# Later fetch of the second batch row's input, with its layer-norm statistics pinned to program order on the Vector engine

A Trainium2 kernel in Tile, reviewed for correctness before it was run.

## The reference

~~~python
import numpy as np
import jax
import jax.numpy as jnp
def _softmax(x, axis=-1):
    return jax.nn.softmax(x, axis=axis)
def _gelu(x):
    return jax.nn.gelu(x, approximate=True)
def _silu(x):
    return jax.nn.silu(x)
def _sigmoid(x):
    return jax.nn.sigmoid(x)
def _layernorm(x, axis=-1, eps=1e-05):
    m = jnp.mean(x, axis=axis, keepdims=True)
    v = jnp.var(x, axis=axis, keepdims=True)
    return (x - m) / jnp.sqrt(v + eps)
def _scatter_add(tgt, idx, src, axis=0):
    return tgt.at[idx].add(src)
def _segment_sum(src, seg, n):
    return jax.ops.segment_sum(src, seg, n)
kernel_name = 'mk_hybrid_d1_jaxref_r4_891d67'
def setup_inputs(seed: int=0):
    np.random.seed(seed)
    _w = jnp.asarray
    def _L0_attn_a_setup():
        import jax, jax.numpy as jnp
        import numpy as np
        from math import log2, floor
        HEADS = 16
        DIM_HEAD = 64
        SCALE = DIM_HEAD ** (-0.5)
        def _get_slopes(heads):
            def pow2_slopes(n):
                start = 2 ** (-2 ** (-(log2(n) - 3)))
                return [start * start ** i for i in range(n)]
            if log2(heads).is_integer():
                return pow2_slopes(heads)
            c = 2 ** floor(log2(heads))
            return pow2_slopes(c) + pow2_slopes(2 * c)[0::2][:heads - c]
        key = jax.random.key(seed)
        k1, k2, k3 = jax.random.split(key, 3)
        b, n, dim = (2, 512, 256)
        inner = HEADS * DIM_HEAD
        x = jax.random.normal(k1, (b, n, dim), dtype=jnp.float32)
        w_qkv = jax.random.normal(k2, (dim, 3 * inner), dtype=jnp.float32) * dim ** (-0.5)
        w_out = jax.random.normal(k3, (inner, dim), dtype=jnp.float32) * inner ** (-0.5)
        b_out = jnp.zeros((dim,), dtype=jnp.float32)
        return {'x': x, 'w_qkv': w_qkv, 'w_out': w_out, 'b_out': b_out}
    _L0_attn_a_in = _L0_attn_a_setup()
    def _L0_attn_b_setup():
        import jax, jax.numpy as jnp
        import numpy as np
        INF_APPROX = 1e+30
        ROTARY_BASE = 10000.0
        D_HEAD = 128
        def _rope(x, base=ROTARY_BASE):
            _, length, _, width = x.shape
            half = width // 2
            positions = jnp.arange(length, dtype=x.dtype)
            dims = jnp.arange(half, dtype=x.dtype)
            ang_freqs = jnp.power(base, -dims / half)
            radians = positions[:, None] * ang_freqs[None, :]
            cos = jnp.cos(radians)[None, :, None, :]
            sin = jnp.sin(radians)[None, :, None, :]
            even, odd = jnp.split(x, 2, axis=-1)
            return jnp.concatenate([even * cos - odd * sin, even * sin + odd * cos], axis=-1)
        key = jax.random.key(seed)
        k1, k2, k3, k4, k5 = jax.random.split(key, 5)
        B, T, M, H, D = (2, 1024, 256, 8, 128)
        n_layer = 24
        x = jax.random.normal(k1, (B, T, M), dtype=jnp.float32)
        std_qkv = M ** (-0.5)
        std_o = (M * 2 * n_layer) ** (-0.5)
        w_aq = jnp.zeros((M, H, D), dtype=jnp.float32)
        w_ak = std_qkv * jax.random.normal(k3, (M, H, D), dtype=jnp.float32)
        w_av = std_qkv * jax.random.normal(k4, (M, H, D), dtype=jnp.float32)
        w_ao = std_o * jax.random.normal(k5, (H, D, M), dtype=jnp.float32)
        return {'x': x, 'w_aq': w_aq, 'w_ak': w_ak, 'w_av': w_av, 'w_ao': w_ao}
    _L0_attn_b_in = _L0_attn_b_setup()
    def _L0_ffn_setup():
        import jax, jax.numpy as jnp
        import numpy as np
        B, S, D = (2, 256, 256)
        E, K, I = (8, 2, 256)
        LIMIT = 7.0
        ALPHA = 1.702
        def _swiglu(t, limit):
            glu = jnp.minimum(t[..., ::2], limit)
            lin = jnp.clip(t[..., 1::2], -limit, limit)
            return glu * jax.nn.sigmoid(ALPHA * glu) * (lin + 1.0)
        key = jax.random.key(seed)
        k0, k1, k2, k3 = jax.random.split(key, 4)
        return {'x': jax.random.normal(k0, (B, S, D), jnp.float32), 'norm_w': jnp.ones((D,), jnp.float32), 'gate_w': jax.random.normal(k1, (E, D), jnp.float32) / np.sqrt(D).astype(np.float32), 'gate_b': jnp.zeros((E,), jnp.float32), 'mlp1_w': jax.random.normal(k2, (E, 2 * I, D), jnp.float32) / np.sqrt(D).astype(np.float32), 'mlp1_b': jnp.zeros((E, 2 * I), jnp.float32), 'mlp2_w': jax.random.normal(k3, (E, D, I), jnp.float32) / np.sqrt(I).astype(np.float32), 'mlp2_b': jnp.zeros((E, D), jnp.float32)}
    _L0_ffn_in = _L0_ffn_setup()
    _d = {'L0_attn_a_x': _L0_attn_a_in['x'], 'L0_attn_a_w_qkv': _L0_attn_a_in['w_qkv'], 'L0_attn_a_w_out': _L0_attn_a_in['w_out'], 'L0_attn_a_b_out': _L0_attn_a_in['b_out'], 'L0_attn_b_w_aq': _L0_attn_b_in['w_aq'], 'L0_attn_b_w_ak': _L0_attn_b_in['w_ak'], 'L0_attn_b_w_av': _L0_attn_b_in['w_av'], 'L0_attn_b_w_ao': _L0_attn_b_in['w_ao'], 'L0_ffn_norm_w': _L0_ffn_in['norm_w'], 'L0_ffn_gate_w': _L0_ffn_in['gate_w'], 'L0_ffn_gate_b': _L0_ffn_in['gate_b'], 'L0_ffn_mlp1_w': _L0_ffn_in['mlp1_w'], 'L0_ffn_mlp1_b': _L0_ffn_in['mlp1_b'], 'L0_ffn_mlp2_w': _L0_ffn_in['mlp2_w'], 'L0_ffn_mlp2_b': _L0_ffn_in['mlp2_b']}
    _x0 = _d['L0_attn_a_x']
    _d['L0_attn_a_x'] = jax.random.normal(jax.random.fold_in(jax.random.key(seed), 1), (8, 512, 256), dtype=_x0.dtype)
    del _x0
    return _d
def reference(L0_attn_a_x, L0_attn_a_w_qkv, L0_attn_a_w_out, L0_attn_a_b_out, L0_attn_b_w_aq, L0_attn_b_w_ak, L0_attn_b_w_av, L0_attn_b_w_ao, L0_ffn_norm_w, L0_ffn_gate_w, L0_ffn_gate_b, L0_ffn_mlp1_w, L0_ffn_mlp1_b, L0_ffn_mlp2_w, L0_ffn_mlp2_b):
    def _L0_attn_a_ref(x, w_qkv, w_out, b_out):
        import jax, jax.numpy as jnp
        import numpy as np
        from math import log2, floor
        HEADS = 16
        DIM_HEAD = 64
        SCALE = DIM_HEAD ** (-0.5)
        def _get_slopes(heads):
            def pow2_slopes(n):
                start = 2 ** (-2 ** (-(log2(n) - 3)))
                return [start * start ** i for i in range(n)]
            if log2(heads).is_integer():
                return pow2_slopes(heads)
            c = 2 ** floor(log2(heads))
            return pow2_slopes(c) + pow2_slopes(2 * c)[0::2][:heads - c]
        b, n, _ = x.shape
        qkv = x @ w_qkv
        q, k, v = jnp.split(qkv, 3, axis=-1)
        def to_heads(t):
            return t.reshape(b, n, HEADS, DIM_HEAD).transpose(0, 2, 1, 3)
        q, k, v = map(to_heads, (q, k, v))
        q = q * SCALE
        sim = jnp.einsum('bhid,bhjd->bhij', q, k)
        slopes = jnp.asarray(_get_slopes(HEADS), dtype=sim.dtype)[:, None, None]
        i = jnp.arange(n)
        rel = -jnp.abs(i[None, :] - i[:, None]).astype(sim.dtype)
        sim = sim + rel[None, :, :] * slopes
        causal = jnp.triu(jnp.ones((n, n), dtype=bool), 1)
        mask_value = -jnp.finfo(sim.dtype).max
        sim = jnp.where(causal, mask_value, sim)
        attn = jax.nn.softmax(sim, axis=-1)
        out = jnp.einsum('bhij,bhjd->bhid', attn, v)
        out = out.transpose(0, 2, 1, 3).reshape(b, n, HEADS * DIM_HEAD)
        return out @ w_out + b_out
    def _L0_attn_b_ref(x, w_aq, w_ak, w_av, w_ao):
        import jax, jax.numpy as jnp
        import numpy as np
        INF_APPROX = 1e+30
        ROTARY_BASE = 10000.0
        D_HEAD = 128
        def _rope(x, base=ROTARY_BASE):
            _, length, _, width = x.shape
            half = width // 2
            positions = jnp.arange(length, dtype=x.dtype)
            dims = jnp.arange(half, dtype=x.dtype)
            ang_freqs = jnp.power(base, -dims / half)
            radians = positions[:, None] * ang_freqs[None, :]
            cos = jnp.cos(radians)[None, :, None, :]
            sin = jnp.sin(radians)[None, :, None, :]
            even, odd = jnp.split(x, 2, axis=-1)
            return jnp.concatenate([even * cos - odd * sin, even * sin + odd * cos], axis=-1)
        B, T, M = x.shape
        q = jnp.einsum('btm,mhd->bthd', x, w_aq)
        k = jnp.einsum('btm,mhd->bthd', x, w_ak)
        v = jnp.einsum('btm,mhd->bthd', x, w_av)
        q = _rope(q)
        k = _rope(k)
        s = jnp.einsum('bihd,bjhd->bhij', q, k) / D_HEAD
        i = jnp.arange(T)[:, None]
        j = jnp.arange(T)[None, :]
        mask = (i < j).astype(x.dtype)[None, None, :, :]
        s = s - jnp.asarray(INF_APPROX, x.dtype) * mask
        p = jax.nn.softmax(s, axis=-1)
        o = jnp.einsum('bhij,bjhd->bihd', p, v)
        r = jnp.einsum('bihd,hdm->bim', o, w_ao)
        return r
    def _L0_ffn_ref(x, norm_w, gate_w, gate_b, mlp1_w, mlp1_b, mlp2_w, mlp2_b):
        import jax, jax.numpy as jnp
        import numpy as np
        B, S, D = (2, 256, 256)
        E, K, I = (8, 2, 256)
        LIMIT = 7.0
        ALPHA = 1.702
        def _swiglu(t, limit):
            glu = jnp.minimum(t[..., ::2], limit)
            lin = jnp.clip(t[..., 1::2], -limit, limit)
            return glu * jax.nn.sigmoid(ALPHA * glu) * (lin + 1.0)
        eps = jnp.finfo(x.dtype).eps
        h = x * jax.lax.rsqrt(jnp.mean(x * x, axis=-1, keepdims=True) + eps) * norm_w
        flat = h.reshape(-1, D)
        logits = flat @ gate_w.T + gate_b
        vals, idx = jax.lax.top_k(logits, K)
        wts = jax.nn.softmax(vals, axis=-1)
        t1 = jnp.einsum('td,efd->tef', flat, mlp1_w) + mlp1_b
        act = _swiglu(t1, LIMIT)
        y = jnp.einsum('tei,edi->ted', act, mlp2_w) + mlp2_b
        sel = jnp.take_along_axis(y, idx[:, :, None], axis=1)
        out = jnp.sum(sel * wts[:, :, None], axis=1).reshape(x.shape)
        return x + out
    x = L0_attn_a_x
    x = x + _L0_attn_a_ref(_layernorm(x, axis=-1), L0_attn_a_w_qkv, L0_attn_a_w_out, L0_attn_a_b_out)
    x = x + _L0_ffn_ref(_layernorm(x, axis=-1), L0_ffn_norm_w, L0_ffn_gate_w, L0_ffn_gate_b, L0_ffn_mlp1_w, L0_ffn_mlp1_b, L0_ffn_mlp2_w, L0_ffn_mlp2_b)
    x = x + _L0_attn_b_ref(_layernorm(x, axis=-1), L0_attn_b_w_aq, L0_attn_b_w_ak, L0_attn_b_w_av, L0_attn_b_w_ao)
    x = x + _L0_ffn_ref(_layernorm(x, axis=-1), L0_ffn_norm_w, L0_ffn_gate_w, L0_ffn_gate_b, L0_ffn_mlp1_w, L0_ffn_mlp1_b, L0_ffn_mlp2_w, L0_ffn_mlp2_b)
    return x
_drawn_inputs = setup_inputs
def setup_inputs(seed=0):
    import zlib
    import numpy as np
    out = dict(_drawn_inputs(seed))
    spreads = {'L0_attn_a_b_out': (0.0, 0.1),
     'L0_attn_b_w_aq': (0.0, 0.8),
     'L0_ffn_norm_w': (1.0, 0.2),
     'L0_ffn_gate_b': (0.0, 0.1),
     'L0_ffn_mlp1_b': (0.0, 0.1),
     'L0_ffn_mlp2_b': (0.0, 0.1)}
    factors = {'L0_attn_b_w_ak': 8.0}
    for name, (base, spread) in spreads.items():
        noise = np.random.default_rng([zlib.crc32(name.encode()), seed]).standard_normal(out[name].shape)
        drawn = base * np.exp(spread * noise) if base else spread * noise
        out[name] = jnp.asarray(drawn.astype(out[name].dtype))
    for name, factor in factors.items():
        out[name] = (out[name] * factor).astype(out[name].dtype)
    return out
~~~

## The kernel before

This version passed the check below.

Parts that the change does not touch are left out, as marked.

~~~python
from contextlib import ExitStack
import numpy as np
import concourse.bass as bass
import concourse.tile as tile
from concourse import mybir
from concourse._compat import with_exitstack
from concourse.masks import make_identity
F32 = mybir.dt.float32
BF16 = mybir.dt.bfloat16
I32 = mybir.dt.int32
AF = mybir.ActivationFunctionType
ALU = mybir.AluOpType
AX = mybir.AxisListType
PSUM = bass.MemoryType.PSUM
DRAM = bass.MemoryType.DRAM
P = 128
NB, T, D = 8, 512, 256
NT = T // P
NC = D // P
INNER = 1024
HEADS_A, DA = 16, 64
HEADS_B, DB = 8, 128
NE, FI = 8, 256
LN_EPS = 1e-5
RMS_EPS = float(np.finfo(np.float32).eps)
LIMIT, ALPHA = 7.0, 1.702
BIG = 3.0e38
SLOPES = [2.0 ** (-0.5 * (i + 1)) for i in range(HEADS_A)]
S_OFF = {3: 0, 2: 512, 0: 896, 1: 1024}
S_BANKS = [(3,), (2, 0), (1,)]
P_OFF = {0: 0, 1: 512, 3: 896, 2: 1024}
P_BANKS = [(0,), (1, 3), (2,)]
PACKED = 1280
NQ = 8
HALF = NQ // 2
STAGES = [(0, 6), (6, NB)]
PAIRS = 2 * STAGES[0][1] * T
SPARE = NE * (P - 1)
FULL = -((SPARE - PAIRS) // P)
TOUCHED = (PAIRS + SPARE) // P
TOTAL = (2 * NB * T + SPARE) // P
BLOCKS = [FULL, TOTAL - FULL]
FIRST = [0, FULL]
REACH = [(0, TOUCHED), (FULL, TOTAL)]
PLANE = NB * T
LEAD = 4
ROWS = 4
DEPTH = 6
AHEAD = 3
W_COLS = NC * 2 * FI + FI // P * D
B_COLS = 2 * FI + D
S_LIMIT = float(1.0 / (1.0 + np.exp(-ALPHA * LIMIT)))
@with_exitstack
def layers(
    ctx: ExitStack,
    tc: tile.TileContext,
    x_in,
    a_qkv,
    a_out,
    a_bout,
    b_q,
    b_k,
    b_v,
    b_o,
    normw,
    gatew,
    gateb,
    w1,
    b1,
    w2,
    b2,
    alibi,
    mask,
    cos,
    sin,
    rank,
    out,
):
    nc = tc.nc
    ctx.enter_context(tc.manual_schedule(engines={mybir.EngineType.PE}))
    const = ctx.enter_context(tc.tile_pool(name="const", bufs=1))
    xpool = ctx.enter_context(tc.tile_pool(name="xpool", bufs=3))
    wpool = ctx.enter_context(tc.tile_pool(name="wpool", bufs=1))
    work = ctx.enter_context(tc.tile_pool(name="work", bufs=2))
    small = ctx.enter_context(tc.tile_pool(name="small", bufs=2))
    route = ctx.enter_context(tc.tile_pool(name="route", bufs=1))
    ps = ctx.enter_context(tc.tile_pool(name="ps", bufs=2, space=PSUM))
    dram = ctx.enter_context(tc.tile_pool(name="dram", bufs=1, space=DRAM))
    def load(pool, shape, src, name, tag=None):
        t = pool.tile(shape, F32, tag=tag or name, name=name)
        nc.sync.dma_start(out=t, in_=src)
        return t
    def by_rows(w):
        return w.rearrange("(c p) n -> p c n", p=P)
    def by_tokens(x):
        return x.rearrange("(t p) d -> p t d", p=P)
    def load_x(src, name):
        return load(xpool, [P, NT, D], by_tokens(src), name, "x")
    X = {0: xpool.tile([P, NT, D], F32, tag="x", name="x0")}
    for t in range(NT):
        (nc.sync, nc.scalar)[t % 2].dma_start(
            out=X[0][:, t, :], in_=x_in[0][t * P : (t + 1) * P, :]
        )
    mask_sb = cos_sb = None
    wq, wk = (wpool.tile([P, NC, INNER], F32, tag=tag, name=f"{tag}_a") for tag in ("wq", "wk"))
    def load_qk(first, end):
        for k, w in enumerate((wq, wk)):
            nc.sync.dma_start(
                out=w[:, :, first:end],
                in_=by_rows(a_qkv[:, k * INNER + first : k * INNER + end]),
            )
    load_qk(0, 2 * P)
    alibi_sb = load(const, [P, T], alibi, "alibi", "bias")
    load_qk(2 * P, INNER)
    bout_sb = load(const, [P, D], a_bout.partition_broadcast(P), "bout", "cos")
    wv = load(wpool, [P, NC, INNER], by_rows(a_qkv[:, 2 * INNER : 3 * INNER]), "wv_a", "wv")
    wo = load(wpool, [P, INNER // P, D], by_rows(a_out), "wo_a", "wo")
    normw_sb = load(const, [P, NC], normw, "normw")
    gatew_sb = load(const, [P, NC, NE], by_rows(gatew), "gatew")
    gateb_sb = load(const, [P, NE], gateb.partition_broadcast(P), "gateb")
    rank_sb = load(const, [P, NT, NE], rank, "rank")
    we_sb = const.tile([P, NE * W_COLS], F32, tag="we", name="we")
    be_sb = const.tile([P, NE * B_COLS], F32, tag="be", name="be")
    for e in range(NE):
        if e == NE // 2:
            X[1] = load_x(x_in[1], "x1")
        o = e * W_COLS
        mid = o + NC * 2 * FI
        nc.sync.dma_start(
            out=we_sb[:, o:mid].rearrange("p (c f) -> p c f", c=NC),
            in_=w1[:, e, :].rearrange("(c p) f -> p c f", p=P),
        )
        nc.sync.dma_start(
            out=we_sb[:, mid : o + W_COLS].rearrange("p (c d) -> p c d", c=FI // P),
            in_=w2[:, e, :].rearrange("(c p) d -> p c d", p=P),
        )
    sin_sb = load(const, [P, T], sin, "sin")
    ident = const.tile([P, P], F32, tag="ident", name="ident")
    make_identity(nc, ident)
    idle = ps.tile([P, P], F32, tag="ps", bufs=8, name="idle")
    for _ in range(24):
        nc.tensor.transpose(idle, ident, ident)
    mhalf = const.tile([P, NT], F32, tag="mhalf", name="mhalf")
    nc.vector.memset(mhalf, -0.5)
    half = const.tile([P, NT], F32, tag="half", name="half")
    nc.vector.memset(half, 0.5)
    gates_sb = const.tile([P, NC, P // NT], F32, tag="gates", name="gates")
    nc.vector.memset(gates_sb, 0.0)
    def iota(shape, pattern, name, multiplier=0, base=0, dtype=F32):
        t = const.tile(shape, dtype, tag=name, name=name)
        nc.gpsimd.iota(
            t,
            pattern=pattern,
            base=base,
            channel_multiplier=multiplier,
            allow_small_or_imprecise_dtypes=True,
        )
        return t
    lane = iota([P, P], [[1, P]], "lane", dtype=BF16)
    part = iota([P, 1], [[0, 1]], "part", 1)
    step_j = iota([P, TOTAL], [[1, TOTAL]], "step_j", dtype=BF16)
    step_p = iota([P, TOTAL], [[P, TOTAL]], "step_p")
    spare = iota([P, TOTAL], [[P, TOTAL]], "spare", 1, 4 * PLANE)
    tiles = iota([P, 2, NB * NT], [[32, 2], [1, NB * NT]], "tiles", 0, 64)
    before = const.tile([P, P], F32, tag="before", name="before")
    nc.vector.tensor_scalar(before, lane, part, None, ALU.is_gt)
    ones = const.tile([P, P], F32, tag="ones", name="ones")
    nc.vector.memset(ones, 1.0)
    def spread_biases():
        b1_sb = work.tile([P, NE * 4], F32, tag="kb", bufs=8, name="b1_p")
        nc.sync.dma_start(out=b1_sb, in_=b1.rearrange("p e m -> p (e m)"))
        b1_ps = ps.tile([NE * 4, P], F32, tag="ps", bufs=8, name="b1_ps")
        nc.tensor.transpose(b1_ps, b1_sb, ident)
        b1_rows = work.tile([NE * 4, P], F32, tag="kb", bufs=8, name="b1_rows")
        nc.vector.tensor_copy(b1_rows, b1_ps)
        b1_flat = dram.tile([NE * 4, P], F32, tag="b1_flat", name="b1_flat")
        nc.sync.dma_start(out=b1_flat, in_=b1_rows)
        for e in range(NE):
            o = e * B_COLS
            nc.sync.dma_start(
                out=be_sb[:, o : o + 2 * FI],
                in_=b1_flat[4 * e : 4 * e + 4, :].rearrange("m k -> (m k)").partition_broadcast(P),
            )
            nc.sync.dma_start(
                out=be_sb[:, o + 2 * FI : o + B_COLS], in_=b2[e].partition_broadcast(P)
            )
    def fold_norm():
        for c in range(NC):
            nc.gpsimd.tensor_scalar(
                gates_sb[:, c, 0:NE], gatew_sb[:, c, :], normw_sb[:, c : c + 1], 1.0, ALU.mult, ALU.mult
            )
        for e in range(NE):
            for c in range(NC):
                w = we_sb[:, e * W_COLS + c * 2 * FI : e * W_COLS + (c + 1) * 2 * FI]
                nc.gpsimd.tensor_scalar(w, w, normw_sb[:, c : c + 1], 1.0, ALU.mult, ALU.mult)
            w = be_sb[:, e * B_COLS + FI : e * B_COLS + 2 * FI]
            nc.gpsimd.tensor_scalar(w, w, 1.0, 1.0, ALU.add, ALU.mult)
    def ln_stats(b, key):
        st = small.tile([P, NT, 6], F32, tag="st", name=f"st_{key}_{b}")
        mv = small.tile([P, NT, 2], F32, tag="mv", name=f"mv_{key}_{b}")
        for t in range(NT):
            nc.vector.bn_stats(out=st[:, t, :], in_=X[b][:, t, :])
            nc.vector.bn_aggr(out=mv[:, t, :], in_=st[:, t, :])
        rs = small.tile([P, NT], F32, tag="rs", name=f"rs_{key}_{b}")
        nc.gpsimd.tensor_scalar(rs, mv[:, :, 1], LN_EPS, 1.0, ALU.add, ALU.mult)
        nc.gpsimd.tensor_tensor(rs, rs, mhalf, ALU.pow)
        return mv, rs
    def normed(b, t, mv, rs, key):
        xn = work.tile([P, D], F32, tag="kb", bufs=8, name=f"xn_{key}_{b}_{t}")
        made = nc.vector.tensor_scalar(
            xn, X[b][:, t, :], mv[:, t, 0:1], rs[:, t : t + 1], ALU.subtract, ALU.mult
        )
        tc.keep_in_program_order(made)
        return xn
    def transposed_banks(b, key):
        return [
            ps.tile([P, T], F32, tag="ps", bufs=8, name=f"xtp_{key}_{b}_{c}") for c in range(NC)
        ]
    def transpose_in(banks, t, src):
        for c in range(NC):
            nc.tensor.transpose(
                banks[c][:, t * P : (t + 1) * P], src[:, c * P : (c + 1) * P], ident
            )
    class Attention:
        def __init__(self, kind):
            self.kind = kind
            self.nh = 2 if kind == "a" else 1
            self.xn, self.xT, self.V, self.O = {}, {}, {}, {}
            self.qk, self.S, self.PT, self.add = {}, {}, {}, {}
        def norm(self, b):
            self.xn[b] = ln_stats(b, self.kind)
        def apply(self, b):
            kind = self.kind
            mv, rs = self.xn[b]
            self.xn[b] = []
            for t in range(NT):
                self.xn[b].append(normed(b, t, mv, rs, kind))
                if kind == "a":
                    nc.gpsimd.tensor_tensor(X[b][:, t, :], X[b][:, t, :], bout_sb, ALU.add)
        def turn_norm(self, b):
            banks = transposed_banks(b, self.kind)
            for t, xn in enumerate(self.xn.pop(b)):
                transpose_in(banks, t, xn)
            self.xT[b] = work.tile([P, NC, T], F32, tag="xT", name=f"xT_{self.kind}_{b}")
            nc.vector.tensor_copy(self.xT[b][:, 0, :], banks[0])
            nc.scalar.copy(self.xT[b][:, 1, :], banks[1])
        def values(self, b, q, u):
            key = f"{self.kind}_{b}_{q}"
            if u == 0:
                self.V[b, q] = work.tile([P, NT, 2 * P], F32, tag="V", name=f"V_{key}")
            vp = ps.tile([P, 2, 2 * P], F32, tag="ps", bufs=8, name=f"vp_{key}_{u}")
            for k in range(2):
                t = 2 * u + k
                for c in range(NC):
                    nc.tensor.matmul(
                        vp[:, k, :],
                        lhsT=self.xT[b][:, c, t * P : (t + 1) * P],
                        rhs=wv[:, c, q * 2 * P : (q + 1) * 2 * P],
                        start=(c == 0),
                        stop=(c == NC - 1),
                    )
            nc.scalar.copy(self.V[b, q][:, 2 * u : 2 * u + 2, :], vp)
        def project(self, b, g, j):
            kind = self.kind
            key = f"{kind}_{b}_{g}"
            if j == 0:
                self.qk[b, g] = work.tile([P, 2, T], F32, tag="qk", name=f"qk_{key}")
            qk = self.qk[b, g]
            w = (wq, wk)[j]
            pp = ps.tile([P, T], F32, tag="ps", bufs=8, name=f"pp_{key}_{j}")
            for c in range(NC):
                nc.tensor.matmul(
                    pp,
                    lhsT=w[:, c, g * P : (g + 1) * P],
                    rhs=self.xT[b][:, c, :],
                    start=(c == 0),
                    stop=(c == NC - 1),
                )
            if kind == "b":
                h = DB // 2
                rot = work.tile([P, T], F32, tag="tmp", bufs=3, name=f"rot_{key}_{j}")
# ... lines 282 to 289 left out
        def scores(self, b, g, n):
# ... lines 291 to 293 left out
            if n == 0:
                rows = []
                for i in range(nh):
                    rows.append(
                        (
                            work.tile([P, PACKED], F32, tag="S", bufs=4, name=f"S_{key}_{i}"),
                            small.tile([P, NT], F32, tag="nm", bufs=4, name=f"nm_{key}_{i}"),
                            small.tile([P, NT], F32, tag="sum", bufs=4, name=f"sum_{key}_{i}"),
# ... lines 302 to 304 left out
                if kind == "a":
                    add = []
                    for i in range(nh):
                        a = work.tile([P, T], F32, tag="tmp", bufs=3, name=f"ali_{key}_{i}")
# ... lines 309 to 318 left out
            sp = [
                ps.tile([P, T], F32, tag="ps", bufs=8, name=f"sp_{key}_{n}_{i}")
# ... lines 321 to 356 left out
            if n == len(S_BANKS) - 1:
                del self.qk[b, g], self.add[b, g]
                for S, nm, sums in self.S[b, g]:
                    nc.vector.reciprocal(sums, sums)
                    for it in (3, 2, 0, 1):
                        s = S[:, S_OFF[it] : S_OFF[it] + (it + 1) * P]
                        mine = it == 3 or (b, g) == (NB - 1, NQ - 1)
                        eng = nc.vector if mine else nc.gpsimd
                        eng.tensor_scalar(s, s, sums[:, it : it + 1], 1.0, ALU.mult, ALU.mult)
        def turn(self, b, g, i, n):
            key = f"{self.kind}_{b}_{g}_{i}"
            S = self.S[b, g][i][0]
            if n == 0:
                self.PT[b, g, i] = work.tile([P, PACKED], F32, tag="PT", name=f"PT_{key}")
            bank = P_BANKS[n]
            base = P_OFF[bank[0]]
            tp = ps.tile([P, T], F32, tag="ps", bufs=8, name=f"tp_{key}_{n}")
# ... lines 374 to 388 left out
        def average(self, b, g):
# ... lines 390 to 392 left out
            PT = [self.PT.pop((b, g, i)) for i in range(nh)]
            if g % HALF == 0:
                self.O[b] = work.tile(
# ... lines 396 to 398 left out
            op = ps.tile([P, T], F32, tag="ps", bufs=8, name=f"op_{key}")
# ... lines 400 to 414 left out
        def project_out(self, b, half, tiles):
            o = self.O[b]
            for t in tiles:
                yp = ps.tile([P, T], F32, tag="ps", bufs=8, name=f"yp_{self.kind}_{b}_{half}_{t}")
# ... lines 419 to 468 left out
    class Experts:
        def __init__(self, kind):
            self.kind = kind
            self.x_mid = dram.tile([NB, T, D], F32, tag=f"x_{kind}", name=f"x_mid_{kind}")
            self.h_all = dram.tile([NB * T, D], F32, tag=f"h_{kind}", name=f"h_all_{kind}")
            self.y_all = dram.tile([2 * PLANE + TOTAL * P, D], F32, tag=f"y_{kind}", name=f"y_{kind}")
# ... lines 475 to 479 left out
        def open_route(self):
            kind = self.kind
            n = NB * NT
            def tile_of(shape, tag, dtype=F32):
                return route.tile(shape, dtype, tag=tag, name=f"{tag}_{kind}")
            self.R = {
                "pick": [tile_of([P, n, NE], f"pick{k}", BF16) for k in range(2)],
                "w": [
                    route.tile([P, n], F32, tag=f"wt{k}_{kind}", name=f"wt{k}_{kind}")
# ... lines 489 to 504 left out
        def norm(self, b):
            kind = self.kind
            mv, rs = ln_stats(b, kind)
            rs2 = small.tile([P, NT], F32, tag="rs2", name=f"rs2_{kind}_{b}")
            nc.gpsimd.tensor_tensor(rs2, rs, rs, ALU.mult)
            nc.gpsimd.tensor_tensor(rs2, rs2, mv[:, :, 1], ALU.mult)
            nc.gpsimd.tensor_scalar(rs2, rs2, RMS_EPS, 1.0, ALU.add, ALU.mult)
            back = small.tile([P, NT], F32, tag="back", name=f"back_{kind}_{b}")
            nc.gpsimd.tensor_tensor(back, rs2, half, ALU.pow)
            nc.gpsimd.tensor_tensor(rs2, rs2, mhalf, ALU.pow)
            nc.gpsimd.tensor_tensor(rs2, rs2, rs, ALU.mult)
            self.hn[b] = mv, rs2, back
        def apply(self, b):
            kind = self.kind
            mv, rs2, back = self.hn[b]
            self.hn[b] = []
            for t in range(NT):
                x = X[b][:, t, :]
                hn = work.tile([P, D], F32, tag="kb", bufs=8, name=f"hn_{kind}_{b}_{t}")
                made = nc.vector.tensor_scalar(
                    hn, x, mv[:, t, 0:1], rs2[:, t : t + 1], ALU.subtract, ALU.mult
                )
                tc.keep_in_program_order(made)
                made = nc.vector.scalar_tensor_tensor(
                    x, hn, back[:, t : t + 1], x, ALU.mult, ALU.add
                )
                tc.keep_in_program_order(made)
                row = b * T + t * P
                nc.sync.dma_start(out=self.h_all[row : row + P, :], in_=hn)
                self.hn[b].append(hn)
            nc.sync.dma_start(out=by_tokens(self.x_mid[b]), in_=X.pop(b))
        def turn_norm(self, b):
# ... lines 537 to 539 left out
            h = work.tile([P, NC, T], F32, tag="xT", name=f"h_{self.kind}_{b}")
# ... lines 541 to 545 left out
        def gates(self, b):
# ... lines 547 to 550 left out
            lp = ps.tile([P, P], F32, tag="ps", bufs=8, name=f"lp_{kind}_{b}")
# ... lines 552 to 560 left out
            lgT = work.tile([P, P], F32, tag="kb", bufs=8, name=f"lgT_{kind}_{b}")
            nc.vector.tensor_copy(lgT, lp)
            self.h[b] = lgT
        def choose(self, b, among_blocks=False):
            kind = self.kind
            r, here = self.place(b)
            lp = ps.tile([P, NT, P // NT], F32, tag="ps", bufs=8, name=f"lt_{kind}_{b}")
            nc.tensor.transpose(lp, self.h.pop(b), ident)
            def t3(tag):
                return small.tile([P, NT, NE], F32, tag=tag, bufs=1, name=f"{tag}_{kind}_{b}")
            def t2(tag):
                return small.tile([P, NT], F32, tag=tag, name=f"{tag}_{kind}_{b}")
# ... lines 573 to 610 left out
        def count(self, b):
# ... lines 612 to 614 left out
            cp = ps.tile([P, 2, NT, NE], F32, tag="ps", bufs=8, name=f"cp_{kind}_{b}")
            for k, m in enumerate((before, ones)):
                nc.tensor.matmul(cp[:, k], lhsT=m, rhs=both, start=True, stop=True)
            place = small.tile([P, NT, NE], F32, tag="place", bufs=1, name=f"place_{kind}_{b}")
# ... lines 619 to 621 left out
            for k in range(2):
                o = small.tile([P, NT, NE], F32, tag="mine", bufs=1, name=f"mine_{kind}_{b}_{k}")
                nc.vector.tensor_tensor(o, r["pick"][k][:, here, :], place, ALU.mult)
                nc.vector.tensor_reduce(r["at"][:, k, here], o, AX.X, ALU.add)
        def rt(self, i, shape, tag, dtype=F32, kept=False):
            return route.tile(
# ... lines 628 to 665 left out
        def experts(self, i):
# ... lines 667 to 672 left out
            for j0 in range(0, nj, most):
                j1 = min(j0 + most, nj)
                wide = [P, j1 - j0, parts * NE]
                past = work.tile(wide, F32, tag="kb", bufs=8, name=f"past_{kind}_{i}_{j0}")
# ... lines 677 to 695 left out
        def slots(self, i, k):
# ... lines 697 to 701 left out
            own = work.tile([P, 3, n], F32, tag="kb", bufs=8, name=f"own_{kind}_{i}_{k}")
            for m, move in enumerate(self.moves):
                o = work.tile([P, n, NE], F32, tag="kb", bufs=8, name=f"of_{kind}_{i}_{k}_{m}")
# ... lines 705 to 714 left out
            number = work.tile([P, 2, n], I32, tag="kb", bufs=8, name=f"number_{kind}_{i}_{k}")
# ... lines 716 to 721 left out
        def pair(self, i, s):
# ... lines 723 to 727 left out
            for k in range(2):
                row = work.tile(
                    [P, NT, P], BF16, tag="kb", bufs=8, name=f"row_{kind}_{i}_{s}_{k}"
                )
                made = nc.vector.tensor_tensor(
                    row,
                    lane.unsqueeze(1).to_broadcast([P, NT, P]),
                    r["low"][:, k, here].unsqueeze(2).to_broadcast([P, NT, P]),
                    ALU.is_equal,
                )
                tc.keep_in_program_order(made)
                col = work.tile(
                    [P, 2, NT, nj], BF16, tag="kb", bufs=8, name=f"col_{kind}_{i}_{s}_{k}"
# ... lines 741 to 756 left out
        def invert(self, i, s):
            r, (j0, j1) = self.R, REACH[i]
            nj = j1 - j0
            tp = ps.tile([P, 2, nj], F32, tag="ps", bufs=8, name=f"inv_{self.kind}_{i}_{s}")
# ... lines 761 to 771 left out
        def tokens(self, i):
# ... lines 773 to 776 left out
            made = work.tile([P, 3, nj], F32, tag="kb", bufs=8, name=f"made_{self.kind}_{i}")
            row_f, free, token_f = (made[:, m, :] for m in range(3))
            nc.vector.tensor_scalar(row_f, mark, float(P), -64.0 * P, ALU.mult, ALU.add)
            nc.vector.tensor_tensor(row_f, row_f, place, ALU.add)
# ... lines 781 to 807 left out
        def gather(self, i, j):
            m = FIRST[i] + j
            if m % ROWS == 0:
                self.rows[m // ROWS] = work.tile(
# ... lines 812 to 819 left out
        def turn_rows(self, i, j):
# ... lines 821 to 823 left out
            tp = ps.tile([P, D], F32, tag="ps", bufs=8, name=f"gtp_{key}")
# ... lines 825 to 829 left out
            else:
                if m == AHEAD:
                    self.turned = work.tile([P, HALF * T // D, D], F32, tag="O", bufs=1, name=f"hT_{self.kind}")
                h = self.turned[:, m % (HALF * T // D), :]
            made = nc.scalar.copy(h, tp)
            tc.keep_in_program_order(made)
            self.hT[i, j] = h
        def at_block(self, i, j, which, engine, cols):
# ... lines 838 to 845 left out
        def first(self, i, j):
# ... lines 847 to 850 left out
            hp = ps.tile([P, 2 * FI], F32, tag="ps", bufs=8, name=f"hp_{key}")
# ... lines 852 to 859 left out
            u = work.tile([P, PACKED], F32, tag="S", bufs=4, name=f"u_{key}")
# ... lines 861 to 863 left out
            nc.vector.tensor_tensor(t, hp, be_sb[:, bass.DynSlice(bat, 2 * FI)], ALU.add)
            made = nc.scalar.activation(s, t[:, 0:FI], AF.Sigmoid, scale=ALPHA)
            tc.keep_in_program_order(made)
            nc.vector.tensor_scalar(lin, lin, 1.0 - LIMIT, 1.0 + LIMIT, ALU.max, ALU.min)
            nc.vector.scalar_tensor_tensor(g, t[:, 0:FI], LIMIT, lin, ALU.min, ALU.mult)
            nc.vector.scalar_tensor_tensor(a, s, S_LIMIT, g, ALU.min, ALU.mult)
            self.act[i, j] = a, wat, bat
        def turn_act(self, i, j):
            key = f"{self.kind}_{i}_{j}"
            a, wat, bat = self.act.pop((i, j))
            tp = ps.tile([P, FI], F32, tag="ps", bufs=8, name=f"atp_{key}")
# ... lines 875 to 878 left out
            if m % 2 == 0:
                self.aT = work.tile([P, 2, FI], F32, tag="tmp", bufs=3, name=f"aT_{key}")
            aT = self.aT[:, m % 2, :]
            made = nc.scalar.copy(aT, tp)
            tc.keep_in_program_order(made)
            self.act[i, j] = aT, wat, bat
        def second(self, i, j):
            key = f"{self.kind}_{i}_{j}"
            aT, wat, bat = self.act.pop((i, j))
            yp = ps.tile([P, D], F32, tag="ps", bufs=8, name=f"y2_{key}")
# ... lines 889 to 897 left out
            if m % ROWS == 0:
                self.ys = work.tile([P, ROWS, D], F32, tag="V", name=f"y_{key}")
            y = self.ys[:, m % ROWS, :]
            nc.vector.tensor_tensor(y, yp, be_sb[:, bass.DynSlice(bat + 2 * FI, D)], ALU.add)
            made = nc.gpsimd.indirect_dma_start(
                out=self.y_all,
                out_offset=bass.IndirectOffsetOnAxis(ap=self.R["row"][i][:, j : j + 1], axis=0),
# ... lines 905 to 907 left out
            group = f"rows_{self.kind}"
            tc.declare_no_dep(made.ins, group=group, reason="the rows of the slots differ")
            tc.add_to_no_dep_group(group, made.ins)
            if len(self.writes) >= TOUCHED:
                tc.declare_no_dep(
                    made.ins, group=f"reads_{self.kind}", reason="no rows of the first stage"
                )
            self.writes.append(made.ins)
        def run(self, aside):
            blocks = [(i, j) for i, n in enumerate(BLOCKS) for j in range(n)]
# ... lines 918 to 928 left out
        def fetch(self, b):
            X[b] = load_x(self.x_mid[b], f"xm_{self.kind}_{b}")
        def fetch_pair(self, b, tag):
            pair = wpool.tile([P, 2, NT, D], F32, tag=tag, name=f"xm_{self.kind}_{b}")
# ... lines 933 to 935 left out
        def read(self, engine, b, out, first, n):
            made = engine.dma_start(
                out=out, in_=self.y_all[first : first + n, :].rearrange("(t p) d -> p t d", p=P)
            )
            early = b < STAGES[0][1]
            writes = self.writes[0 : TOUCHED if early else TOTAL]
            for write in writes:
                tc.add_manual_dep(
                    made.ins,
                    write.name,
                    mybir.DependencyInfo(
# ... lines 947 to 950 left out
            if early:
                for write in self.writes[TOUCHED:]:
                    tc.declare_no_dep(made.ins, write, reason="no rows of the first stage")
                tc.add_to_no_dep_group(f"reads_{self.kind}", made.ins)
        def collect(self, b, tiles, tag, engines):
            m = b * NT + tiles[0]
            bufs = {"S": 4, "xT": 2, "PT": 2, "qk": 2, "tmp": 3}[tag]
            got = work.tile(
# ... lines 959 to 967 left out
        def add(self, b, tiles, shared=False):
            got = self.got[b, tiles[0]]
            for n, t in enumerate(tiles):
                m = b * NT + t
                xs = X[b][:, t, :]
                for k in range(2):
                    row, w = got[:, k, n, :], self.R["w"][k][:, m : m + 1]
                    if k and shared:
                        made = nc.scalar.mul(row, row, w)
                        tc.keep_in_program_order(made)
                        nc.gpsimd.tensor_tensor(xs, xs, row, ALU.add)
                        continue
                    made = nc.vector.scalar_tensor_tensor(xs, row, w, xs, ALU.mult, ALU.add)
                    tc.keep_in_program_order(made)
    def weights_b():
        nonlocal wq, wk, wv, wo, mask_sb, cos_sb
        wq = load(wpool, [P, NC, INNER], by_rows(b_q), "wq_b", "wq")
        wk = load(wpool, [P, NC, INNER], by_rows(b_k), "wk_b", "wk")
        cos_sb = load(const, [P, T], cos, "cos")
        mask_sb = load(const, [P, T], mask, "mask", "bias")
        wv = load(wpool, [P, NC, INNER], by_rows(b_v), "wv_b", "wv")
        wo = load(wpool, [P, INNER // P, D], by_rows(b_o), "wo_b", "wo")
    def layer(att, exp, more):
        todo, left = {}, []
        def put(b, g, k, piece):
            if b < NB:
                todo.setdefault((b, g, k), []).append(piece)
            else:
                left.append(piece)
        for (b, g, k), piece in more:
            put(b, g, k, piece)
        for b in range(NB):
            for q in range(NQ // 2):
                early = att.kind == "b" and q % 2 == 0 and (b, q) != (0, 0)
                for u in range(NT // 2):
                    n = b * NQ + 2 * q - (early and u == 0)
                    put(n // NQ, n % NQ, u + 1, lambda b=b, q=q, u=u: att.values(b, q, u))
            for k in range(2):
                tt = (2 * k, 2 * k + 1)
                put(b, 5, k + 1, lambda b=b, tt=tt: att.project_out(b, 0, tt))
            if b + 1 < NB:
                put(b, 5, 1, lambda b=b: att.norm(b + 1))
                put(b, 6, 1, lambda b=b: att.apply(b + 1))
                put(b, 6, 2, lambda b=b: att.turn_norm(b + 1))
        for b in range(NB):
            for k in range(2):
                tt = (2 * k, 2 * k + 1)
                put(b + 1, 1, k + 1, lambda b=b, tt=tt: att.project_out(b, 1, tt))
            put(b + 1, 1, 2, lambda b=b: exp.norm(b))
            put(b + 1, 2, 1, lambda b=b: exp.apply(b))
            put(b + 1, 3, 1, lambda b=b: exp.turn_norm(b))
            put(b + 1, 4, 1, lambda b=b: exp.gates(b))
            put(b + 1, 5, 1, lambda b=b: exp.choose(b, b + 1 == NB))
            put(b + 1, 6, 1, lambda b=b: exp.count(b))
        at = [(6, 6, 2), (6, 7, 1), (6, 7, 2), (7, 0, 1), (7, 1, 1), (7, 2, 1), (7, 3, 1)]
        at += [(7, 4, 1), (7, 5, 1), (7, 6, 1)]
        for key, piece in zip(at, exp.sorting(0), strict=True):
            put(*key, piece)
        steps = [(b, g) for b in range(NB) for g in range(NQ)]
        for n, cur in enumerate(steps):
            def extra(k, cur=cur):
                for piece in todo.get((*cur, k), ()):
                    piece()
            att.step(
                steps[n - 1] if n else None,
                cur,
                steps[n + 1] if n + 1 < len(steps) else None,
                extra,
            )
        last = steps[-1]
        def turn_last():
            for i in range(att.nh):
                for n in range(len(P_BANKS)):
                    att.turn(*last, i, n)
        return [turn_last, lambda: att.average(*last)] + left
    def flush(left, exp):
        turns = (0, 2, 2, 2, 3, 5, 8, 10, 12, 14)
        aside = {}
        for n, piece in zip(turns, left, strict=True):
            aside.setdefault(n, []).append(piece)
        for n, piece in zip((16, 18, 20, 22, 25, 28), exp.sorting(1), strict=True):
            aside[n] = [piece]
        return aside
    both_queues = (nc.sync, nc.sync)
    def fetch_a(b):
        X[b] = load_x(x_in[b], f"x{b}")
    att_a, exp_a = Attention("a"), Experts("f1")
    att_b, exp_b = Attention("b"), Experts("f2")
    done = TOUCHED + DEPTH
    att_a.norm(0)
    att_a.apply(0)
    att_a.turn_norm(0)
    att_a.project(0, 0, 0)
    att_a.project(0, 0, 1)
    more = [((0, 3, 1), spread_biases), ((1, 0, 1), fold_norm)]
    more += [((b, 1, 1), lambda b=b: fetch_a(b + 1)) for b in range(1, NB - 1)]
    aside = flush(layer(att_a, exp_a, more), exp_a)
    aside.setdefault(6, []).append(weights_b)
    aside[done] = [lambda: exp_a.fetch(0)]
    for k, tag in enumerate(("xT", "PT")):
        tt = (2 * k, 2 * k + 1)
        aside[done].append(lambda tt=tt, tag=tag: exp_a.collect(0, tt, tag, both_queues))
        aside[done + 3 + k] = [lambda tt=tt: exp_a.add(0, tt)]
    aside[done + 5] = [lambda: att_b.norm(0)]
    aside[done + 6] = [lambda: att_b.apply(0)]
    aside[done + 7] = [lambda: att_b.turn_norm(0)]
    for k in range(2):
        aside[TOTAL - 2 + k] = [lambda k=k: att_b.project(0, 0, k)]
        aside[TOTAL + 1 + k] = [lambda k=k: att_b.project(0, 1, k)]
    exp_a.run(aside)
    more = []
    for b in range(NB - 1):
        more.append(((b, 0, 1), lambda b=b: exp_a.fetch(b + 1)))
        for t in range(NT):
            more.append(((b, t, 1), lambda b=b, t=t: exp_a.collect(b + 1, (t,), "tmp", both_queues)))
            more.append(((b, t + 1, 1), lambda b=b, t=t: exp_a.add(b + 1, (t,))))
    aside = flush(layer(att_b, exp_b, more), exp_b)
    def store(b, tiles, engine):
        engine.dma_start(
            out=by_tokens(out[b])[:, tiles[0] : tiles[-1] + 1, :],
            in_=X[b][:, tiles[0] : tiles[-1] + 1, :],
        )
    for k, tag in enumerate(("wq", "wk", "wv", "wo")):
        aside.setdefault(24 + 6 * k, []).append(lambda k=k, tag=tag: exp_b.fetch_pair(2 * k, tag))
    halves = [(b, tt) for b in range(*STAGES[0]) for tt in ((0, 1), (2, 3))]
    for k, (b, tt) in enumerate(halves):
        n = done + 3 * k // 2
        tag = ("xT", "PT")[k % 2] if k not in (8, 9) else "qk"
        aside.setdefault(n, []).append(
            lambda b=b, tt=tt, tag=tag: exp_b.collect(b, tt, tag, both_queues)
        )
        aside.setdefault(n + 4, []).append(
            lambda b=b, tt=tt, n=n: exp_b.add(b, tt, n + 4 >= TOTAL - LEAD)
        )
        aside.setdefault(n + 6, []).append(lambda b=b, tt=tt: store(b, tt, nc.sync))
    end = TOTAL + DEPTH
    exp_b.run(aside)
    last = [(b, tt) for b in range(*STAGES[1]) for tt in ((0, 1), (2, 3))]
    for b, tt in last:
        exp_b.collect(b, tt, "S", (nc.sync, nc.scalar))
    for m in range(end, n + 7):
        for piece in aside.get(m, ()):
            piece()
    for k, (b, tt) in enumerate(last):
        exp_b.add(b, tt)
        store(b, tt, (nc.sync, nc.scalar)[k % 2])
def _tables():
    p = np.arange(P)[:, None]
    m = np.arange(T)[None, :] - (T - P)
    alibi = np.where(m <= p, (m - p).astype(np.float32), np.float32(-BIG)).astype(np.float32)
    mask = np.where(m <= p, np.float32(0.0), np.float32(-1e30)).astype(np.float32)
    half = DB // 2
    freq = np.power(
        np.float32(10000.0), -np.arange(half, dtype=np.float32) / np.float32(half)
    ).astype(np.float32)
    rad = (np.arange(T, dtype=np.float32)[None, :] * freq[:, None]).astype(np.float32)
    c, s = np.cos(rad).astype(np.float32), np.sin(rad).astype(np.float32)
    rank = np.broadcast_to((NE - np.arange(NE)).astype(np.float32), (P, NT, NE))
    return {
        "alibi": alibi,
        "mask": mask,
        "cos": np.concatenate([c, c]),
        "sin": np.concatenate([s, -s]),
        "rank": np.ascontiguousarray(rank),
    }
def kernel(**inputs):
    import concourse.bacc as bacc
    from concourse.bass_utils import run_bass_kernel_spmd
    i = {k: np.asarray(v) for k, v in inputs.items()}
    w1 = i["L0_ffn_mlp1_w"]
    w1 = np.concatenate([w1[:, 0::2, :], w1[:, 1::2, :]], axis=1).transpose(2, 0, 1)
    b1 = i["L0_ffn_mlp1_b"]
    b1 = np.concatenate([b1[:, 0::2], b1[:, 1::2]], axis=1)
    b1 = b1.reshape(NE, 4, P).transpose(2, 0, 1)
    arrays = {
        "x_in": i["L0_attn_a_x"],
        "a_qkv": i["L0_attn_a_w_qkv"],
        "a_out": i["L0_attn_a_w_out"],
# ... lines 1146 to 1161 left out
    for name, a in arrays.items():
        a = np.ascontiguousarray(a)
        given[f"{name}_dram"] = a
        args[name] = nc.dram_tensor(
            f"{name}_dram", a.shape, mybir.dt.from_np(a.dtype), kind="ExternalInput"
        ).ap()
    out = nc.dram_tensor("out_dram", (NB, T, D), F32, kind="ExternalOutput").ap()
# ... lines 1169 to 1173 left out
~~~

## The change

The load of `x_in[1]` leaves the start-up stream of expert weights and joins the other rows' fetches: `fetch_a(b + 1)` now runs for every `b` in `range(NB - 1)`, so row 1 is requested at step (0, 1, 1). The weights and the tables behind them can then arrive sooner. Because row 1 now arrives closer to its use, its `bn_stats` and `bn_aggr` instructions are kept in program order.

~~~diff
--- before.py
+++ after.py
@@ -121,10 +121,8 @@
     rank_sb = load(const, [P, NT, NE], rank, "rank")
     we_sb = const.tile([P, NE * W_COLS], F32, tag="we", name="we")
     be_sb = const.tile([P, NE * B_COLS], F32, tag="be", name="be")
     for e in range(NE):
-        if e == NE // 2:
-            X[1] = load_x(x_in[1], "x1")
         o = e * W_COLS
         mid = o + NC * 2 * FI
         nc.sync.dma_start(
             out=we_sb[:, o:mid].rearrange("p (c f) -> p c f", c=NC),
@@ -198,10 +196,15 @@
     def ln_stats(b, key):
         st = small.tile([P, NT, 6], F32, tag="st", name=f"st_{key}_{b}")
         mv = small.tile([P, NT, 2], F32, tag="mv", name=f"mv_{key}_{b}")
         for t in range(NT):
-            nc.vector.bn_stats(out=st[:, t, :], in_=X[b][:, t, :])
-            nc.vector.bn_aggr(out=mv[:, t, :], in_=st[:, t, :])
+            late = (key, b) == ("a", 1)
+            made = nc.vector.bn_stats(out=st[:, t, :], in_=X[b][:, t, :])
+            if late:
+                tc.keep_in_program_order(made)
+            made = nc.vector.bn_aggr(out=mv[:, t, :], in_=st[:, t, :])
+            if late:
+                tc.keep_in_program_order(made)
         rs = small.tile([P, NT], F32, tag="rs", name=f"rs_{key}_{b}")
         nc.gpsimd.tensor_scalar(rs, mv[:, :, 1], LN_EPS, 1.0, ALU.add, ALU.mult)
         nc.gpsimd.tensor_tensor(rs, rs, mhalf, ALU.pow)
         return mv, rs
@@ -1059,9 +1062,9 @@
     att_a.turn_norm(0)
     att_a.project(0, 0, 0)
     att_a.project(0, 0, 1)
     more = [((0, 3, 1), spread_biases), ((1, 0, 1), fold_norm)]
-    more += [((b, 1, 1), lambda b=b: fetch_a(b + 1)) for b in range(1, NB - 1)]
+    more += [((b, 1, 1), lambda b=b: fetch_a(b + 1)) for b in range(NB - 1)]
     aside = flush(layer(att_a, exp_a, more), exp_a)
     aside.setdefault(6, []).append(weights_b)
     aside[done] = [lambda: exp_a.fetch(0)]
     for k, tag in enumerate(("xT", "PT")):
~~~

## The check

The check is the build for the chip, then a run in the instruction-level simulator with its race detector on. The run must end, and the outputs must be finite and agree with the reference within bounds. The ways it can end:

A. it passes
B. a data race: two accesses to the same memory (SBUF, PSUM or DRAM) that nothing orders, a PSUM bank conflict among them
C. a semaphore race: a wait that different increments can meet, or an increment or clear that is not ordered with a wait and can change what the wait sees
D. deadlock or hang: instructions wait on each other for ever, whether the build finds the cycle, the simulator stops, or the run times out
E. NaN or inf turns up in an output or on the way
F. wrong values: finite, but they differ from the reference by more than the check allows
G. a read of memory that was never written or still holds another tile's data, or an access out of bounds
H. the build refuses the kernel: no space, an operand or instruction that the hardware rules do not allow, or a check of the builder such as low-precision accumulation
I. the chip stops the program with an error

## The review, before the run

**Does every reader of `X[1]` still follow its load?** The first reader is `att.norm(1)`, put at (0, 5, 1). Next comes `att.apply(1)` at (0, 6, 1), where `normed` and the `bout_sb` add use the tile. The new load is put at (0, 1, 1), four steps before `norm`. That `todo` entry is reached because layer b already hangs `exp_a.collect(1, (0,), ...)` on (0, 1, 1) through the same `att.step` and `extra`. There is no KeyError and no read before the write. The load-to-`bn_stats` dependency is an ordinary tile dependency, so its semaphore is generated.

**Is each row fetched exactly once?** `range(NB - 1)` gives b = 0..6, so rows 1 to 7 are fetched; row 0 is loaded by hand at the top. The removed block was the only other load of row 1. The name `x1` is produced once.

**Slots of tag `x`, bufs=3.**
- Row 0 lives until `X.pop(0)` in `exp.apply(0)` at (1, 2, 1).
- Row 1 is now written from (0, 1, 1), row 2 from (1, 1, 1), so three tiles are live at most.
- Row 3 at (2, 1, 1) takes row 0's slot, which is released by the `x_mid` store after (1, 2, 1).
- First-write order is still x0, x1, x2 and so on. Row 1 finds a free slot and waits for nothing.

**The kept instructions.** This is the place that deserves the least trust, because an in-order constraint can close a cycle through slots.
- The eight new kept Vector instructions write `st_a_1` and `mv_a_1`. Both tags have bufs=2 and only `st_a_0` and `mv_a_0` came before, so each finds its second slot unused.
- Their only input is the row-1 DMA on the SP queue.
- The SP traffic ahead of that load in the code is plain loads from inputs into their first tiles, and none waits for Vector or PE.
- The SP transfers that do depend on compute, the `b1_flat` store and its spreads in `spread_biases`, come at (0, 3, 1), after the load.
- The Vector chain therefore waits on SP, and SP waits on nothing that the chain produces.
- PE, which is manually ordered, needs the row-1 result only at `turn_norm(1)`, put at (0, 6, 2). That is after `norm` (0, 5, 1) and `apply` (0, 6, 1). Vector work before the statistics in the code, kept or not, belongs to earlier pieces, whose PE producers, where they have any, are also earlier. No cycle forms.

**Scope of `late`.** `(key, b) == ("a", 1)` matches only attention a, row 1. Keys `b`, `f1` and `f2` take the old path. `made` is the return value of a Vector builder, handed over as in `normed`.

**Other buffers.** The `kb` tiles (`xn`, `b1_p`, `b1_rows`) keep their order. PSUM use and matmul flags are unchanged. `we_sb` is still loaded in the same loop before `fold_norm` at (1, 0, 1), with the same destinations. The in-place `bout_sb` add on `X[1]` still follows `normed`'s read, with the same tracked dependencies.

**The `strict=True` zips in `flush`.** The added entry has b = 0 < `NB`, so it goes to `todo`, not `left`. `left` still has two pieces plus eight (two `project_out`, then norm, apply, turn_norm, gates, choose, count). That is ten, which matches `turns`.

**DMA rules.** The transfer is the same [128, 4, 256] F32 load, on the same queue, with the same access pattern as for rows 2 to 7. The DMA page of the Trainium skill says that only the full completion count means the data has landed. The generated wait before `bn_stats` covers that.

**Numerics.** The same operations run on the same values, and only their time of issue changes. An effect on speed is possible, an effect on results is not.

Chances: A 94%, B 1%, C 0.5%, D 2.5%, E 0.3%, F 0.4%, G 0.5%, H 0.7%, I 0.1%.

Forecast: A

## The result

The version passed the check. It also gave the right result on a Trainium2 chip.

## An earlier try

An earlier version of this change deadlocked:

~~~text
DeadlockException: Deadlock detected!
Tile run_f2_12740 (needed by I-12748, InstMemset from kernel.py::505) is waiting for a slot of tag 'run' of pool 'route' (bufs=1); all of that tag's slots are held by run_f1_1780.
Tile sum_f2_12747 (needed by I-16868, InstMemset from kernel.py::647) is waiting for a slot of tag 'sum' of pool 'route' (bufs=1); all of that tag's slots are held by sum_f1_1787.
Tile size_f2_12743 (needed by I-16869, InstMemset from kernel.py::648) is waiting for a slot of tag 'size' of pool 'route' (bufs=1); all of that tag's slots are held by size_f1_1783.
Tile x3_2457 (needed by I-2458, InstDMACopy from kernel.py::91) is waiting for a slot of tag 'x' of pool 'xpool' (bufs=3); all of that tag's slots are held by x0_80, x1_376, x2_1368.
Tile wq_b_9147 (needed by I-9148, InstDMACopy from kernel.py::91) is waiting for a slot of tag 'wq' of pool 'wpool' (bufs=1); all of that tag's slots are held by wq_a_85.
Tile wk_b_9149 (needed by I-9150, InstDMACopy from kernel.py::91) is waiting for a slot of tag 'wk' of pool 'wpool' (bufs=1); all of that tag's slots are held by wk_a_86.
[cut]
~~~

From that version to this one:

~~~diff
--- before.py
+++ after.py
@@ -191,23 +191,25 @@
             for c in range(NC):
                 w = we_sb[:, e * W_COLS + c * 2 * FI : e * W_COLS + (c + 1) * 2 * FI]
                 nc.gpsimd.tensor_scalar(w, w, normw_sb[:, c : c + 1], 1.0, ALU.mult, ALU.mult)
             w = be_sb[:, e * B_COLS + FI : e * B_COLS + 2 * FI]
             nc.gpsimd.tensor_scalar(w, w, 1.0, 1.0, ALU.add, ALU.mult)
     def ln_stats(b, key):
         st = small.tile([P, NT, 6], F32, tag="st", name=f"st_{key}_{b}")
         mv = small.tile([P, NT, 2], F32, tag="mv", name=f"mv_{key}_{b}")
         for t in range(NT):
-            made = [nc.vector.bn_stats(out=st[:, t, :], in_=X[b][:, t, :])]
-            made.append(nc.vector.bn_aggr(out=mv[:, t, :], in_=st[:, t, :]))
-            if (key, b) == ("a", 1):
-                for m in made:
-                    tc.keep_in_program_order(m)
+            late = (key, b) == ("a", 1)
+            made = nc.vector.bn_stats(out=st[:, t, :], in_=X[b][:, t, :])
+            if late:
+                tc.keep_in_program_order(made)
+            made = nc.vector.bn_aggr(out=mv[:, t, :], in_=st[:, t, :])
+            if late:
+                tc.keep_in_program_order(made)
         rs = small.tile([P, NT], F32, tag="rs", name=f"rs_{key}_{b}")
         nc.gpsimd.tensor_scalar(rs, mv[:, :, 1], LN_EPS, 1.0, ALU.add, ALU.mult)
         nc.gpsimd.tensor_tensor(rs, rs, mhalf, ALU.pow)
         return mv, rs
     def normed(b, t, mv, rs, key):
         xn = work.tile([P, D], F32, tag="kb", bufs=8, name=f"xn_{key}_{b}_{t}")
         made = nc.vector.tensor_scalar(
             xn, X[b][:, t, :], mv[:, t, 0:1], rs[:, t : t + 1], ALU.subtract, ALU.mult
         )
~~~

## Which parts matter

Each of these was run through the same check:

- the change without its part at lines 125 to 126 (from `if e == NE // 2:`) of the kernel before: passed the check
- the change without its part at lines 202 to 203 (from `nc.vector.bn_stats(out=st[:, t, :], in_=X[b][:, t, :])`) of the kernel before: passed the check

## Why

**Row 1 is still loaded before it is read.** `fetch_a(1)` is put at (0, 1, 1). Its first reader, `att.norm(1)`, is put at (0, 5, 1), and `att.apply(1)` at (0, 6, 1). The load writes the tile that `bn_stats(out=st[:, t, :], in_=X[b][:, t, :])` reads, so the dependency is tracked and the wait is generated. Moving the load changes when it is issued, not the dependency that orders its readers behind it.

**The slots of tag `x` suffice.** With `bufs=3`, x0, x1 and x2 take the three slots. x2 is fetched at (1, 1, 1). x0's last access is the `x_mid` store in `exp.apply(0)` at (1, 2, 1). x3 is fetched at (2, 1, 1), after that store in the code, so it can reuse x0's slot.

The run with the old load left in place also passed. In that version both loads of row 1 exist, and the first tile is replaced in `X` before any reader. Removing the early load is therefore not needed for correctness.

**The pinned statistics hold.** Eight Vector instructions are kept: four `bn_stats` and four `bn_aggr`, in the order in which they are created. For its data each waits for the row-1 load or for the instruction just before it. `st_a_1` and `mv_a_1` take the second slots of tags with `bufs=2`. The run without the pinning also passed, so the later load needs no pin to be correct.

**The small slip that broke it is shown by the earlier try.** That version created `bn_stats` and `bn_aggr` first, collected both in a list, and then called `tc.keep_in_program_order(m)` on each. It deadlocked. The version that passes pins each instruction right after making it and before the next one exists. That is the only difference shown between the two. The set of pinned instructions and their order of creation are the same, so the moment of the call decides.

One reading fits. The call may order its instruction behind whatever the builder has traced by then. Called after `bn_aggr` exists, a pin on `bn_stats` could place it behind the instruction that reads its output, and the two would wait on each other. The body of `keep_in_program_order` is not shown, so this is an inference.

**The printed lines look like backlog.** In code order x0, x1 and x2 are the holders and x3 is the later waiter. x3 waits for a slot held by earlier tiles that were never released. Likewise `wq_b` and `wk_b` wait for `wq_a` and `wk_a`, and the f2 route tiles wait for f1 tiles. For `x`, x0's last use at (1, 2, 1) comes before x3's first write at (2, 1, 1) in the code, so that line alone does not close a ring. The lines agree with a stall before x0's release at (1, 2, 1). The text is cut, and no printed line names the stuck statistics.

**Not settled.** Which instructions formed the cycle is not printed. Pinning only `bn_stats` or only `bn_aggr` was not run. Keeping the old `range(1, NB - 1)` without the early load was not run either; by the code, `X[1]` would then be missing at `att.norm(1)`. No timing is shown, so whether the later load helps is open.

## On a chip

The version gave the right result on a Trainium2 chip, so for this program the simulator's verdict on its values was confirmed there; this rests on the stated result. Nothing shown gives a time, so any gain in speed is open.

## The review in hindsight

The forecast was right. What decided it was tracing the load at (0, 1, 1) against `att.norm(1)` at (0, 5, 1), counting the three `x` slots up to x3 at (2, 1, 1), and then checking that the pinned Vector chain takes its data from the row-1 load and that Vector work before it belongs to earlier pieces. It also rightly named the pinned instructions as the place to trust least.

The check there was thin on one point. It covered slots and producers, and noted that `made` was "handed over as in `normed`", but it did not check that each call comes directly after its instruction is made. The earlier try shows that this placement separates the passing version from a deadlock. `normed` and `Experts.apply` both follow that habit, so the pattern was in the code to compare against.

One small slip: the `collect` that layer b hangs on (0, 1, 1) is `collect(1, (1,), ...)`, since the key is `(b, t, 1)`. The conclusion drawn from it is not affected.

## What to carry to other kernels

When instructions are pinned to program order by a call on the builder, check where each call stands relative to the creation of the next instruction, not only which instructions are pinned. Here, pinning both after creating both deadlocked, and pinning each at once passed. In a slot deadlock report, put the holder's last use and the waiter's first write in code order first: lines where that last use comes earlier may be backlog, and the cause may be an ordering edge that the report does not name. When a load moves later, recount the live tiles of its tag and confirm that its first reader still follows it.
